# A change to a kernel

A Trainium2 kernel in raw Bass. Each change is traced through the code before it is run; then its result is given, and at the end why.

## The inputs

From the reference program:

~~~python
kernel_name = 'mk_seq_preln_d2_jaxref_r8_b7c2e4'
~~~

The reference program's inputs, by name, type and shape:

~~~text
L0_attn_x: float32 [8, 1024, 128]
L0_attn_Wq: float32 [256, 128]
L0_attn_Wkv_down: float32 [64, 128]
L0_attn_Wk_up: float32 [256, 64]
L0_attn_Wv_up: float32 [256, 64]
L0_attn_Wo: float32 [128, 256]
L0_ffn_gate_w: float32 [14, 128]
L0_ffn_w1: float32 [14, 128, 256]
L0_ffn_b1: float32 [14, 256]
L0_ffn_w2: float32 [14, 256, 128]
L0_ffn_b2: float32 [14, 128]
L1_attn_Wq: float32 [128, 128]
L1_attn_Wk: float32 [128, 128]
L1_attn_Wv: float32 [128, 128]
L1_attn_Wo: float32 [128, 128]
L1_ffn_router_w: float32 [8, 128]
L1_ffn_W1: float32 [8, 128, 512]
L1_ffn_b1: float32 [8, 512]
L1_ffn_W2: float32 [8, 512, 128]
L1_ffn_b2: float32 [8, 128]
~~~

## The kernel

This version passes the check below. Parts that the changes do not touch are left out, as marked.

~~~python
from contextlib import ExitStack
import concourse.bass as bass
from concourse import mybir
F32 = mybir.dt.float32
BF16 = mybir.dt.bfloat16
F16 = mybir.dt.float16
I32 = mybir.dt.int32
U32 = mybir.dt.uint32
ALU = mybir.AluOpType
ACT = mybir.ActivationFunctionType
AX = mybir.AxisListType
P = 128
B, T, D = 8, 1024, 128
NTOK = B * T
TILES = NTOK // P
G = 4
GT = G * P
GROUPS = TILES // G
H0, DH0, LR = 8, 32, 64
HW0 = H0 * DH0
UNITS = B * H0
KT = T // P
HALF = 512
# ... lines 24 to 28 left out
E0, F0 = 14, 256
E1, F1 = 8, 512
BT = 256
REGION = NTOK + BT
# ... lines 33 to 76 left out
def project(nc, c, X, x_in, w, q2, k2, v0, ESCALE):
    with ExitStack() as ctx:
        def sb(name, shape, dt=F32):
            return ctx.enter_context(nc.sbuf_tensor(name, shape, dt))
# ... lines 81 to 92 left out
        p_xT = ctx.enter_context(nc.psum_tensor("pj_pxT", [P, GT], F32))
        p_lat = ctx.enter_context(nc.psum_tensor("pj_plat", [P, GT], F32))
        p_qk = ctx.enter_context(nc.psum_tensor("pj_pqk", [P, 4, GT], F32))
        p_v = ctx.enter_context(nc.psum_tensor("pj_pv", [P, G, HW0], F32))
# ... lines 97 to 105 left out
        def after(g, n=1):
# ... lines 107 to 111 left out
        def from_first(eng, sem, value):
            if not (isinstance(value, int) and value <= 0):
                eng.wait_ge(sem, value)
# ... lines 115 to 155 left out
        def _(pe):
            def turn(g):
# ... lines 158 to 160 left out
                for t in range(G):
                    mm = nc.tensor.transpose(p_xT[:, t * P:(t + 1) * P], xn[:, t, :], c["ident"][:, :])
                mm.then_inc(pxT_d, 1)
            def iteration(g):
                n = number(g)
                if exists(g):
# ... lines 167 to 170 left out
                    for cc in range(2):
                        mm = nc.tensor.matmul(p_qk[:, cc, :], wq[:, cc * P:(cc + 1) * P], xT[:, :], start=True, stop=True)
# ... lines 173 to 175 left out
                    for cc in range(2):
                        mm = nc.tensor.matmul(p_qk[:, 2 + cc, :], wku[:, cc * P:(cc + 1) * P], lat[:, :], start=True, stop=True)
# ... lines 178 to 180 left out
                if exists(g):
                    from_first(pe, v_d, n)
                    for t in range(G):
                        mm = nc.tensor.matmul(p_v[:, t, :], lat[:, t * P:(t + 1) * P], wvu[:, :], start=True, stop=True)
# ... lines 185 to 188 left out
            nc.tensor.matmul(norms[:, 0:HW0 + LR], c["ones"][:, :], squares[:, 0:HW0 + LR], start=True, stop=True)
            nc.tensor.matmul(norms[:, 512:512 + HW0], c["ones"][0:LR, :], squares[0:LR, HW0 + LR:2 * HW0 + LR],
                             start=True, stop=True).then_inc(norms_d, 1)
# ... lines 192 to 196 left out
        def _(act):
# ... lines 198 to 202 left out
            def normalise(g):
# ... lines 204 to 206 left out
                for t in range(G):
                    last = nc.scalar.activation(xn[:, t, :], x_of(g)[:, t, :], ACT.Identity,
# ... lines 209 to 231 left out
        def _(dve):
            def moments(g):
                n = number(g)
                apart(dve, x_arrived[g[1]], (g[0] + 1) * 16, passed)
                for t in range(G):
                    last = nc.vector.bn_stats(stats[:, t, :], x_of(g)[:, t, :])
                last.then_inc(stats_d, 1)
                apart(dve, stats_d, 2 * n + 1, passed)
                for t in range(G):
                    last = nc.vector.bn_aggr(mv[:, t, :], stats[:, t, :])
# ... lines 242 to 265 left out
            def bounds():
                norms = p_v[:, :, :].rearrange("p t w -> p (t w)")
                dve.wait_ge(norms_d, 1)
                nc.vector.tensor_reduce(bound[:, 0:1], norms[:, 0:HW0], AX.X, ALU.max).then_inc(bounds_d, 1)
                nc.vector.tensor_reduce(bound[:, 1:2], norms[:, 512:512 + HW0], AX.X, ALU.max).then_inc(bounds_d, 1)
                nc.vector.tensor_reduce(bound[:, 2:3], norms[:, HW0:HW0 + LR], AX.X, ALU.add).then_inc(bounds_d, 1)
# ... lines 272 to 277 left out
                def step(ins):
                    n[0] += 1
                    ins.then_inc(bounds_d, 1)
                    dve.wait_ge(bounds_d, n[0])
# ... lines 282 to 290 left out
            def iteration(g):
# ... lines 292 to 298 left out
                if exists(g):
# ... lines 300 to 303 left out
                    nc.vector.tensor_copy(vs[:, :, half * G:(half + 1) * G, :].rearrange("p h k d -> p k h d"),
                                          p_v[:, :, :].rearrange("p k (h d) -> p k h d", h=H0)).then_inc(v_d, 1)
# ... lines 306 to 309 left out
            scale_weights()
            groups(dve, iteration, 0)
SLOTS = 4
# ... lines 313 to 320 stand in the diff
def attend(nc, c, X, GATE, SLOT, tabs, q2, k2, v0, o0, inv0, xs, xn0, W0, w, ESCALE):
    with ExitStack() as ctx:
        def sb(name, shape, dt=F32):
            return ctx.enter_context(nc.sbuf_tensor(name, shape, dt))
        sem = semaphores(ctx, nc, "at", True)
        KA, KB = 3 * DH0, 3 * DH0 + 2
        Q = T // 4
        qa = [sb(f"qa{s}", [KB, T], F16) for s in range(SLOTS)]
        ka = [sb(f"ka{s}", [KB, T], F16) for s in range(SLOTS)]
        v = [sb(f"vh{s}", [P, KT, DH0]) for s in range(SLOTS)]
        probs = [sb(f"probs{k}", [P, T]) for k in range(KT)]
        sum_p = [sb(f"sum_p{i}", [P, T]) for i in range(2)]
        halfmax, rowmax = [sb(f"halfmax{i}", [P, KT, 2]) for i in range(2)], sb("rowmax", [P, KT])
        max_hi, max_lo = (sb(n, [KT, P], F16) for n in ("max_hi", "max_lo"))
        od = [sb(f"od{s}", [P, 2, Q]) for s in range(SLOTS)]
# ... lines 336 to 343 stand in the diff
        weights_in = sem("weights_in")
        few_in, inv_stored, last_inv, last_o = (sem(n) for n in ("few_in", "inv_stored", "last_inv", "last_o"))
        inv_in = [sem(f"inv_in{i}") for i in range(2)]
        (ones_d, max_scores, max_read, max_row, max_T, max_parts, max_hi_d, max_in, scores,
         probs_d, pv_d, sum_p_d, den_d, od_d, inv_d, o_d, passed) = (
            sem(f"{n}") for n in ("ones", "max_scores", "max_read", "max_row", "max_T",
                                     "max_parts", "max_hi_d", "max_in", "scores", "probs", "pv",
                                     "sum_p", "den", "od", "inv", "o", "passed"))
        ST, NX, FIRST = KT, 3, 12
        wo, wg, oT = sb("r_wo", [P, 2, D]), sb("r_wg", [P, E0]), [sb(f"r_oT{i}", [P, 2, GT]) for i in range(2)]
        xn = [[sb(f"r_xn{i}{j}", [P, G, D]) for j in range(2)] for i in range(NX)]
# ... lines 355 to 377 stand in the diff
        rows_out = [sem(f"rows_out{i}") for i in range(NX)]
        kept = [sem(f"kept{i}") for i in range(NX)]
        PV0, O0, OD0, INV0, DEN0, SP0, ONE = SLOTS * KT, SLOTS, 2, 2, 3, len(POOL_SUMS) + 1, 1
        LOADS, LAST = 5, UNITS - 1
        block = ctx.enter_context(nc.Block())
        def from_first(eng, sem, value):
            if value > 0:
                eng.wait_ge(sem, value)
        def group_of(T_, g):
            return T_[:, g * GT:(g + 1) * GT].rearrange("p (t d) -> p t d", t=G)
        def sequence(gap, piece):
            b, rest = divmod(gap - FIRST - piece, H0)
            return b if rest == 0 and 0 <= b < B else None
        @block.sync
        def _(sp):
            def load(u):
# ... lines 394 to 398 left out
                sp.dma_start(qa[s][0:2 * DH0, :], parts(q2, slice(0, 1)).broadcast_to([DH0, 2, T])).then_inc(operands_in[s], 16)
# ... lines 400 to 415 left out
            def gather_sums(u):
                apart(sp, od_d, OD0 + u + 1, passed)
                apart(sp, inv_d, INV0 + u - 1, passed)
                sp.dma_start(few[u % 2][:, :], od[u % SLOTS][0:P:DH0, 1, :]).then_inc(few_in, 16)
# ... lines 420 to 422 left out
            def spread_inverses(u):
                apart(sp, inv_stored, ONE + (u + 1) * 16, passed)
                apart(sp, o_d, O0 + u - 1, passed)
                sp.dma_start(inv[u % 2][:, :], inv0[u:u + 1].rearrange("o (j q) -> (o j) q", j=4).unsqueeze(1)
                             .broadcast_to([4, DH0, Q])).then_inc(inv_in[u % 2], 16)
# ... lines 428 to 436 left out
            def keep_rows(b):
                apart(sp, xn_d, 2 * b + 2, passed)
                for i in range(2):
                    sp.dma_start(xn0[:, (2 * b + i) * GT:(2 * b + i + 1) * GT],
                                 xn[b % NX][i][:, :, :].rearrange("p t d -> p (t d)")).then_inc(kept[b % NX], 16)
# ... lines 442 to 453 left out
            sp.dma_start(W0[:, :, W:W + D], w["b2"].unsqueeze(0).broadcast_to([P, E0, D])).then_inc(weights_in, 16)
            load(SLOTS)
            sp.wait_ge(zeros_d, 1)
# ... lines 457 to 481 left out
            sp.wait_ge(tabs_d, 1 + TAIL_STEPS)
            zero_tails(sp, xs, lambda e: zeros[:, :, :], tabs, range(0, E0 // 2), E0, tails_out[0])
            sp.wait_ge(weights_in, (E0 + 4) * 16)
            sp.wait_ge(surplus_out, surplus_of(2, E0) * 16)
            for i in range(NX):
                sp.wait_ge(kept[i], len(range(i, B, NX)) * 32)
            sp.wait_ge(tails_out[0], E0 // 2 * 16)
        @block.gpsimd
        def _(pool):
            def normalise(u):
                pool.wait_ge(inv_in[u % 2], ONE + (u // 2 + 1) * 16)
# ... lines 493 to 503 stand in the diff
            def head(u):
                i = u % 2
                pool.wait_ge(den_d, DEN0 + u - 1)
                for n, k in enumerate(POOL_SUMS):
                    pool.wait_ge(probs_d, u * SCORES + 2 * k + 2)
# ... lines 509 to 518 left out
            pool.wait_ge(ones_d, SLOTS)
            nc.gpsimd.memset(zeros[:, :, :], 0.0).then_inc(zeros_d, 1)
            pool.wait_ge(zeros_d, 1)
            pool.sem_inc(sum_p_d, SP0)
            pool.sem_inc(o_d, O0)
            for u in range(UNITS):
# ... lines 525 to 531 stand in the diff
                pool.wait_ge(rows_out[i], len(range(i, B, NX)) * ST * 2 * 16)
        def max_place(s, n):
            return s * RING + (n if n < TURN else n + 1)
        def max_bank(s, n):
            return p_m[MAX_BANKS[max_place(s, n)]]
        def turn_place(s):
            return (s + 1) % SLOTS * RING + TURN
# ... lines 539 to 543 left out
        def _(pe):
            def max_bank_read(u, place):
                at = place % RING - last_use(MAX_BANKS, place)
                ago, at = (1, at + RING) if at < 0 else (0, at)
# ... lines 548 to 550 left out
                elif u >= ago:
                    pe.wait_ge(max_read, (u - ago) * SCORES + (at if at < TURN else at - 1) + 1)
            def max_half(u, n):
                s = u % SLOTS
                if n == 0:
                    pe.wait_ge(operands_in[s], (u // SLOTS + 1) * LOADS * 16)
                max_bank_read(u, max_place(s, n))
                for j in range(4):
                    mm = nc.tensor.matmul(max_bank(s, n)[j * DH0:(j + 1) * DH0, :],
# ... lines 560 to 562 left out
                mm.then_inc(max_scores, 1)
# ... lines 564 to 568 left out
                nc.tensor.matmul(turn_bank(s)[0:KT, 0:P], rowmax[:, :], c["ident"][:, :], start=True, stop=True,
                                 tile_position=(0, 0)).then_inc(max_T, 1)
            def score(u, k, h):
# ... lines 572 to 578 left out
                for j in range(4):
                    cols = slice(k * P + j * DH0, k * P + (j + 1) * DH0)
                    mm = nc.tensor.matmul(score_bank(s, k, h)[j * DH0:(j + 1) * DH0, :], ka[s][:, cols], qa[s][:, q],
                                          start=True, stop=True, tile_position=(0, j * DH0))
                mm.then_inc(scores, 1)
            def spread(u, col, lhs, rhs, start, stop):
                for j in range(4):
                    mm = nc.tensor.matmul(p_o[u % 2][j * DH0:(j + 1) * DH0, col, :], lhs, rhs[:, j * Q:(j + 1) * Q],
                                          start=start, stop=stop, skip_group_check=True, tile_position=(0, j * DH0))
                return mm
            def values(u, k):
                pe.wait_ge(probs_d, u * SCORES + 2 * k + 2)
                if k == 0:
                    pe.wait_ge(od_d, OD0 + u - 1)
                spread(u, 0, v[u % SLOTS][:, k, :], probs[k], k == 0, k == KT - 1).then_inc(pv_d, 1)
            def denominators(u):
                pe.wait_ge(sum_p_d, SP0 + (u + 1) * len(POOL_SUMS))
                spread(u, 1, c["ones"][:, 0:DH0], sum_p[u % 2], False, False)
                for k in range(len(POOL_SUMS) + 1, KT):
                    last = spread(u, 1, c["ones"][:, 0:DH0], probs[k], False, k == KT - 1)
                last.then_inc(den_d, 1)
# ... lines 600 to 607 left out
            def attention(b, i):
                pe.wait_ge(oT_in[i], (b + 1) * 32)
                if i:
                    pe.wait_ge(x_d, 2 * b + 1)
                else:
# ... lines 613 to 618 stand in the diff
                                              start=(cc == 0), stop=(cc == 1))
                mm.then_inc(y_d, 1)
            def turn(b, i):
                pe.wait_ge(xn_d, 2 * b + i + 1)
                if i:
                    pe.wait_ge(shift_d, 2 * b + 1)
# ... lines 625 to 630 stand in the diff
            def logits(b, i):
                pe.wait_ge(xT_d, 2 * b + i + 1)
                for t in range(G):
                    mm = nc.tensor.matmul(gate_ps[:, t, :], xT[:, t * P:(t + 1) * P], wg[:, :], start=True, stop=True)
                mm.then_inc(gate_d, 1)
            def ranks(b):
                pe.wait_ge(shift_d, 2 * b + 2)
# ... lines 638 to 646 stand in the diff
                    logits(b, 0)
                b = sequence(gap, 6)
                if b is not None:
                    logits(b, 1)
            def behind(gap):
                b = sequence(gap, 0)
                if b == 0:
                    pe.wait_ge(weights_in, (E0 + 4) * 16)
                if b is not None:
                    attention(b, 0)
                b = sequence(gap, 1)
                if b is not None:
                    attention(b, 1)
                b = sequence(gap, 4)
                if b is not None:
                    turn(b, 0)
# ... lines 663 to 669 stand in the diff
            pe.sem_inc(den_d, DEN0)
            pe.wait_ge(ones_d, SLOTS)
            for n in range(SCORES):
                max_half(0, n)
            for n in range(SCORES):
# ... lines 675 to 695 left out
            logits(B - 2, 0)
            turn(B - 2, 1)
            logits(B - 2, 1)
            ranks(B - 2)
            for i in range(2):
                attention(B - 1, i)
            for i in range(2):
# ... lines 703 to 711 stand in the diff
                act.wait_ge(den_d, DEN0 + u + 1)
                act.wait_ge(o_d, O0 + u - SLOTS + 1)
                nc.scalar.copy(od[u % SLOTS][:, :, :], p_o[u % 2][:, :, :]).then_inc(od_d, 1)
# ... lines 715 to 717 left out
            def normalise(b, i, t):
# ... lines 719 to 722 left out
                ins = nc.scalar.activation(xn[b % NX][i][:, t, :], group_of(X, 2 * b + i)[:, t, :], ACT.Identity,
# ... lines 724 to 726 left out
            def copy_turned(b, i):
                act.wait_ge(pxT_d, 2 * b + i + 1)
                nc.scalar.copy(xT[:, :], p_r[:, :]).then_inc(xT_d, 1)
# ... lines 730 to 735 stand in the diff
                    if b is not None:
                        normalise(b, 0, k - 4)
                else:
                    b = sequence(h, 5)
                    if b is not None:
                        normalise(b, 1, k)
                if k == 6:
                    for i in range(2):
                        b = sequence(h, 5 + i)
                        if b is not None:
                            copy_turned(b, i)
# ... lines 747 to 752 stand in the diff
                    if k == 4:
                        b = sequence(u, 4)
                        if b is not None:
# ... lines 756 to 762 left out
                        act.wait_ge(sum_p_d, SP0 + (u - 1) * len(POOL_SUMS) + 1 + (POOL_SUMS.index(k) if k else 0))
                    for h in range(2):
                        act.wait_ge(scores, u * SCORES + 2 * k + h + 1)
                        nc.scalar.activation(probs[k][:, h * HALF:(h + 1) * HALF], score_bank(u % SLOTS, k, h)[:, :], ACT.Exp,
                                             scale=ESCALE[:, 0:1]).then_inc(probs_d, 1)
                    behind_tile(u, k)
            for b in range(B - 2, B):
                roots(b)
                for i in range(2):
                    for t in range(G):
                        normalise(b, i, t)
# ... lines 774 to 779 stand in the diff
        @block.vector
        def _(dve):
            def half_max(u, n):
                dve.wait_ge(max_scores, u * SCORES + n + 1)
                nc.vector.reduce_max(halfmax[u % 2][:, n // 2, n % 2:n % 2 + 1], max_bank(u % SLOTS, n)[:, :], AX.X).then_inc(max_read, 1)
            def row_maxima(u):
                dve.wait_ge(max_read, (u + 1) * SCORES)
                nc.vector.reduce_max(rowmax[:, :], halfmax[u % 2][:, :, :], AX.X).then_inc(max_row, 1)
            def split_maxima(u):
# ... lines 789 to 793 left out
                nc.vector.scalar_tensor_tensor(out=max_lo[:, :], in0=turned, scalar=-1.0 / MAX_UNIT,
                                               in1=max_hi[:, :], op0=ALU.mult, op1=ALU.subtract).then_inc(max_parts, 1)
            def invert(u):
                dve.wait_ge(few_in, ONE + (u + 1) * 16)
                nc.vector.reciprocal(few[u % 2][:, :], few[u % 2][:, :]).then_inc(inv_d, 1)
            def add_attention(b, i):
                g = 2 * b + i
                dve.wait_ge(y_d, g + 1)
                nc.vector.tensor_tensor(group_of(X, g), group_of(X, g), y_ps, ALU.add).then_inc(x_d, 1)
                dve.wait_ge(x_d, g + 1)
                for t in range(G):
                    last = nc.vector.bn_stats(stats[:, i * G + t, :], group_of(X, g)[:, t, :])
                last.then_inc(stats_d, 1)
                dve.wait_ge(stats_d, 2 * g + 1)
                for t in range(G):
                    last = nc.vector.bn_aggr(mv[:, i * G + t, :], stats[:, i * G + t, :])
                last.then_inc(stats_d, 1)
# ... lines 811 to 814 left out
            def scales(b):
                dve.wait_ge(root_d, b + 1)
                nc.vector.reciprocal(rstd[:, :], rstd[:, :]).then_inc(rstd_d, 1)
# ... lines 818 to 820 left out
            def shift_logits(b, i):
                g = 2 * b + i
                dve.wait_ge(gate_d, g + 1)
                nc.vector.tensor_reduce(top[:, :], gate_ps, AX.X, ALU.max).then_inc(top_d, 1)
                dve.wait_ge(top_d, g + 1)
                nc.vector.tensor_tensor(prob[:, i * G:(i + 1) * G, :], gate_ps, top[:, :].unsqueeze(2).broadcast_to([P, G, E0]),
                                        ALU.subtract).then_inc(shift_d, 1)
            def best_two(b):
                dve.wait_ge(exp_d, b + 1)
                nc.vector.tensor_reduce(total[:, :], prob[:, :, :], AX.X, ALU.add).then_inc(choice, 1)
# ... lines 831 to 839 stand in the diff
            def find_experts(b):
                dve.wait_ge(choice, 4 * b + 4)
# ... lines 842 to 886 stand in the diff
                    shift_logits(b, 0)
                b = sequence(gap, 6)
                if b is not None:
                    shift_logits(b, 1)
                b = sequence(gap, 8)
                if b is not None:
                    find_experts(b)
                b = sequence(gap, 1)
                if b is not None:
                    add_attention(b, 0)
                b = sequence(gap, 2)
                if b is not None:
# ... lines 899 to 914 stand in the diff
            def segment(u):
                if u + 1 < UNITS:
                    row_maxima(u + 1)
                for n in range(SCORES):
                    if n == TURN:
                        if u + 1 < UNITS:
                            split_maxima(u + 1)
                        if u >= 2:
                            invert(u - 2)
                        route(u - 1)
                    if u + 2 < UNITS:
# ... lines 926 to 933 stand in the diff
            for n in range(SCORES):
                if n == TURN:
                    split_maxima(0)
                half_max(1, n)
            for u in range(UNITS):
# ... lines 939 to 941 left out
            apart(dve, den_d, DEN0 + UNITS, passed)
            dve.wait_ge(o_d, O0 + UNITS - 2)
            nc.vector.reciprocal(inv[end][:, :], p_o[end][:, 1, :]).then_inc(last_inv, 1)
# ... lines 945 to 954 stand in the diff
                        add_attention(b, i)
                    scales(b)
                for i in range(2):
# ... lines 958 to 974 stand in the diff
        ins.then_inc(done, 1)
        n[0] += 1
        dve.wait_ge(done, n[0])
    R = NTOK // BT
    region = tabs["region"]
    step(nc.vector.tensor_scalar(region[:, :], c["iota"][:, 0:experts], float(REGION), None, ALU.mult))
    step(nc.vector.tensor_tensor(tabs["tail"][:, :], region[:, :], count, ALU.add))
# ... lines 982 to 984 left out
    step(nc.vector.tensor_scalar(cmp[:, 0:R], c["iota"][:, 0:R], float(BT), None, ALU.mult))
# ... lines 986 to 991 left out
    shape = [P, blocks, experts]
    step(nc.vector.tensor_tensor(je, c["iota"][:, 0:blocks].unsqueeze(2).broadcast_to(shape),
                                 upto[:, :].unsqueeze(1).broadcast_to(shape), ALU.is_ge))
# ... lines 995 to 997 left out
    step(nc.vector.tensor_tensor(first[:, :], c["iota"][:, 0:blocks], first[:, :], ALU.subtract))
# ... lines 999 to 1002 left out
def find_rows(nc, dve, tabs, experts, SLOT, done):
    def step(n, ins):
        ins.then_inc(done, 1)
        dve.wait_ge(done, n)
    region, used, upto = tabs["region"], tabs["used"], tabs["upto"]
    slotf, over, jump = tabs["slotf"], tabs["over"], tabs["jump"]
    shape = [P, slotf.shape[1], experts - 1]
    step(1, nc.vector.tensor_tensor(upto[:, :], upto[:, :], used[:, :], ALU.subtract))
# ... lines 1011 to 1023 stand in the diff
    wide = {"cmp": 128, "region": experts, "used": experts, "upto": experts, "zero": experts, "past": blocks, "first": blocks,
            "ge": max(blocks, NTOK // BT) * experts, "live": blocks, "jump": experts - 1, "slotf": slots,
            "moved": slots}
    tabs = {n: ctx.enter_context(nc.sbuf_tensor(f"{name}_{n}", [P, w], F32)) for n, w in wide.items()}
    tabs["over"] = ctx.enter_context(nc.sbuf_tensor(f"{name}_over", [P, slots, experts - 1], F32))
    for n, w in (("row", blocks), ("expert", blocks), ("tail", experts)):
        tabs[n] = ctx.enter_context(nc.sbuf_tensor(f"{name}_{n}", [P, w], I32))
# ... lines 1031 to 1039 left out
def experts(nc, c, name, odd, E, F, act_fn, tabs, blocks, surplus, weights, xs, ys, named, kept=()):
    with ExitStack() as ctx:
        def sb(n, shape, dt=F32):
            return ctx.enter_context(nc.sbuf_tensor(f"{name}_{n}", shape, dt))
        sem = semaphores(ctx, nc, name, odd)
        def ps(n, shape):
            return ctx.enter_context(nc.psum_tensor(f"{name}_{n}", shape, F32))
# ... lines 1047 to 1068 left out
        def turn(pe, j, s, q):
            pe.wait_ge(rows_in[s], (q + 1) * 16)
            for t in range(NT):
                mm = nc.tensor.transpose(p_xT[s % 2][:, t * P:(t + 1) * P], xb[s][:, t, 0:D], c["ident"][:, :])
            mm.then_inc(pxT_d, 1)
        def hidden(pe, j, s, q):
            pe.wait_ge(taken, j + 1)
            pe.wait_ge(xT_d, j + 1)
            for f in range(NF):
                mm = nc.tensor.matmul(p_h[s % 2][:, f, :], w1[s][:, f * P:(f + 1) * P], xT[s % 2][:, :], start=True, stop=True)
            mm.then_inc(ph_d, 1)
        def outputs(pe, j, s, q):
            pe.wait_ge(h_d, j + 1)
            pe.wait_ge(y_d, Y0 + j - 1)
            for t in range(NT):
                for f in range(NF):
                    mm = nc.tensor.matmul(p_y[s % 2][:, t * P:(t + 1) * P], h[s % 2][:, f, t * P:(t + 1) * P], w2[s][:, f, :],
# ... lines 1086 to 1091 left out
        def activate(act, j, s, q):
            act.wait_ge(ph_d, PH0 + j + 1)
            act.wait_ge(py_d, PY0 + j - 1)
            for f in range(NF):
                last = nc.scalar.activation(h[s % 2][:, f, :], p_h[s % 2][:, f, :], act_fn, bias=b1[s][:, f:f + 1])
# ... lines 1097 to 1135 left out
            def step(r, k):
                for offset, part in parts:
                    m = k + offset
                    part(eng, r * AHEAD + m, m % AHEAD, r + m // AHEAD)
# ... lines 1140 to 1209 left out
def linear(nc, c, X, XN, GATE, SLOT, BESTP, HOT, W1, w, ys):
    with ExitStack() as ctx:
        def sb(name, shape, dt=F32):
            return ctx.enter_context(nc.sbuf_tensor(f"ln_{name}", shape, dt))
        sem = semaphores(ctx, nc, "ln", True)
        def ps(name, shape):
            return ctx.enter_context(nc.psum_tensor(f"ln_{name}", shape, F32))
        wqkv, wo, wr = sb("wqkv", [P, 3 * D]), sb("wo", [P, D]), sb("wr", [P, E1])
        slot = [sb(f"slot{i}", [P, G * 2], I32) for i in range(2)]
# ... lines 1219 to 1231 left out
        top, total = sb("top", [P, G]), sb("total", [P, G])
        shifted, prob, rank = (sb(n, [P, G, E1]) for n in ("shifted", "prob", "rank"))
# ... lines 1234 to 1238 left out
        S = {n: sem(n) for n in (
            "w_in", "ones", "mask", "x_a", "x_c", "stats_a", "stats_c", "root_a", "root_c",
            "rstd_a", "rstd_c", "xn_a", "xn_c", "pxT_a", "pxT_c", "xT_a", "xT_c", "qkv", "qk", "v", "pqT", "qT",
            "kc", "kv", "st", "raw", "state", "cum", "prev", "prod", "o", "poT", "oT", "y", "kept", "logits", "shift",
            "exp", "passed", "w1_in", "moe", "clip", "den", "num", "sum", "eps", "slots", "gated", "top", "router")}
# ... lines 1244 to 1246 left out
        def after(g, n=1):
# ... lines 1248 to 1252 left out
        def from_first(eng, name, value):
            if not (isinstance(value, int) and value <= 0):
                eng.wait_ge(S[name], value)
# ... lines 1256 to 1357 left out
                    mm = nc.tensor.transpose(p_T[:, t * P:(t + 1) * P], src[:, t, :], c["ident"][:, :])
# ... lines 1359 to 1375 left out
                nc.tensor.transpose(p_T[:, 0:P], qk[t % 2][:, 0:D], c["ident"][:, :]).then_inc(S["pqT"], 1)
# ... lines 1377 to 1600 left out
                nc.vector.tensor_reduce(top[:, :], logits, AX.X, ALU.max).then_inc(S["top"], 1)
# ... lines 1602 to 1650 left out
            nc.vector.tensor_scalar(order[:, :], c["iota"][:, 0:E1], -1.0, float(E1), ALU.mult, ALU.add).then_inc(S["eps"], 1)
# ... lines 1652 to 1654 left out
def capacity(nc, c, X, XN, BESTP, HOT, tabs, xs):
    with ExitStack() as ctx:
        def sb(name, shape, dt=F32):
            return ctx.enter_context(nc.sbuf_tensor(f"cp_{name}", shape, dt))
        sem = semaphores(ctx, nc, "cp", False)
        ET = [P, E1, TILES]
        p_of, place, tiles_before, reset = (sb(n, ET) for n in ("p_of", "place", "before", "reset"))
        cmp, equal, keep = (sb(n, ET, F16) for n in ("cmp", "equal", "keep"))
        count, level, room, start, zero, first_of = (sb(n, [P, E1]) for n in ("count", "level", "room", "start", "zero", "first_of"))
        SPLIT = P // E1
        PER = NTOK // SPLIT
        own, stri, ones = (sb(n, [P, P], F16) for n in ("own", "stri", "ones"))
        turned, probs, above = sb("turned", [P, E1 // 2, P]), sb("probs", [P, PER]), sb("above", [P, PER])
        trial, rise, base = (sb(n, [P, 1]) for n in ("trial", "rise", "base_"))
        part = sb("part", [P, 1], F16)
        slotf, token = sb("slotf", [P, TILES]), sb("token", [P, TILES])
        R = 4
        xn = [sb(f"xn{s}", [P, G, 2 * D + 1]) for s in range(R)]
        slot = [sb(f"slot{s}", [P, G], I32) for s in range(R)]
        zeros = sb("zeros", [P, E1 + surplus_of(1, E1), BT // P, 2 * D + 1])
        p_count = ctx.enter_context(nc.psum_tensor("cp_p_count", [P, 512], F32))
        p_turned = ctx.enter_context(nc.psum_tensor("cp_p_turned", [P, E1 // 2, P], F32))
# ... lines 1677 to 1679 left out
            sem(n) for n in ("step", "counted", "total", "loop", "ranks", "slots", "copied", "surplus_out", "tails_out", "passed"))
        own_d, hot_d, pturned_d, turned_d, probs_in, tried, level_d, kept_d = (
            sem(n) for n in ("own", "hot", "pturned", "turned", "probs_in", "tried", "level", "kept"))
        tokens_d, sent, masks_d = sem("tokens"), sem("sent"), sem("masks")
        rows_out = [sem(f"rows_out{s}") for s in range(R)]
# ... lines 1685 to 1691 left out
                mm = nc.tensor.transpose(p_turned[:, b, :], p_of[:, 2 * b:2 * b + 2, :].rearrange("p e t -> p (e t)"), c["ident"][:, :])
# ... lines 1693 to 1698 left out
            nc.tensor.matmul(p_count[:, 0:E1], c["ones"][:, :], level[:, :], start=True, stop=True).then_inc(total_d, 1)
            pe.wait_ge(counted, 1)
            nc.tensor.matmul(p_count[:, 0:E1], c["ones"][:, :], count[:, :], start=True, stop=True).then_inc(total_d, 1)
# ... lines 1702 to 1709 left out
            def step(ins):
                n[0] += 1
                ins.then_inc(step_d, 1)
                dve.wait_ge(step_d, n[0])
# ... lines 1714 to 1716 left out
            step(nc.vector.tensor_scalar(start[:, :], c["iota"][:, 0:E1], float(REGION), None, ALU.mult))
# ... lines 1718 to 1823 left out
def program(nc, a, out, upto=99):
    with ExitStack() as ctx:
        def sb(n, shape, dt=F32):
            return ctx.enter_context(nc.sbuf_tensor(n, shape, dt))
        def dram(n, shape, dt=F32):
            return nc.dram_tensor(n, shape, dt, kind="Internal").ap()
        c = {n: sb(f"c_{n}", [P, P]) for n in ("ident", "tri", "stri", "ones", "iota")}
        X = sb("X", [P, TILES * D])
# ... lines 1832 to 1834 left out
        GATE, SLOT = sb("GATE", [P, TILES * 2]), sb("SLOT", [P, TILES * 2], I32)
# ... lines 1836 to 1884 left out
~~~

## The check

Each version is built for the chip and then run in the instruction-level simulator with its race detector on. The run must end, and the outputs must be finite and agree with the reference within bounds. A version can fail by a data race, a semaphore race, a deadlock, NaN or inf, wrong values, a read of memory that it has not written, or a refusal by the build. The simulator fills memory that was never written with NaN and refuses most reads of bytes that still belong to an earlier tile.

## Change 1, to the kernel above

~~~diff
--- before.py
+++ after.py
@@ -313,8 +313,8 @@
 TURN = 4
 SCORES = 2 * KT
 RING = SCORES + 1
-SCORE_BANKS = tuple(i % 3 for i in range(SLOTS * SCORES - 4)) + (0, 1, 0, 2)
-MAX_BANKS = tuple(i % 2 for i in range(SLOTS * RING))
+SCORE_BANKS = tuple(i % 2 for i in range(SLOTS * SCORES))
+MAX_BANKS = tuple(i % 3 for i in range(SLOTS * RING))
 POOL_SUMS = (1, 2, 3, 4)
 def last_use(banks, i):
     return next(d for d in range(1, len(banks)) if banks[i - d] == banks[i])
@@ -336,8 +336,8 @@
         few = [sb(f"few{i}", [P, KT]) for i in range(2)]
         inv = [sb(f"inverse{i}", [P, Q]) for i in range(2)]
         ot = [sb(f"ot{i}", [P, Q]) for i in range(2)]
-        p_s = [ctx.enter_context(nc.psum_tensor(f"p_s{i}", [P, HALF], F32)) for i in range(3)]
-        p_m = [ctx.enter_context(nc.psum_tensor(f"p_m{i}", [P, HALF], F32)) for i in range(2)]
+        p_s = [ctx.enter_context(nc.psum_tensor(f"p_s{i}", [P, HALF], F32)) for i in range(2)]
+        p_m = [ctx.enter_context(nc.psum_tensor(f"p_m{i}", [P, HALF], F32)) for i in range(3)]
         p_o = [ctx.enter_context(nc.psum_tensor(f"p_o{i}", [P, 2, Q], F32)) for i in range(2)]
         operands_in = [sem(f"operands_in{s}") for s in range(SLOTS)]
         o_out = [sem(f"o_out{i}") for i in range(2)]
@@ -355,23 +355,21 @@
         slot = [sb(f"r_slot{i}", [P, ST * 2], I32) for i in range(NX)]
         stats, mv, rstd, shift = sb("r_stats", [P, ST, 6]), sb("r_mv", [P, ST, 2]), sb("r_rstd", [P, ST]), sb("r_shift", [P, ST])
         xT = sb("r_xT", [P, GT])
-        top, total, prob = sb("r_top", [P, G]), sb("r_total", [P, ST]), sb("r_prob", [P, ST, E0])
+        top, total, sums, prob = sb("r_top", [P, G]), sb("r_total", [P, ST]), sb("r_sums", [P, TILES]), sb("r_prob", [P, ST, E0])
         best, at = sb("r_best", [P, ST, 8]), sb("r_at", [P, ST, 8], U32)
-        atf, slotf = sb("r_atf", [P, ST, 2]), sb("r_slotf", [P, ST, 2])
-        hot, both = sb("r_hot", [P, ST, 2, E0]), sb("r_both", [P, ST, E0])
-        seen = sb("r_seen", [P, ST + 1, E0])
-        now, start = sb("r_now", [P, E0]), sb("r_start", [P, E0])
-        place, placed = sb("r_place", [P, ST, E0]), sb("r_placed", [P, ST, 2, E0])
+        hot, both = sb("r_hot", [P, 2, ST, E0]), sb("r_both", [P, ST, E0])
+        now, start, base = sb("r_now", [P, E0]), sb("r_start", [P, E0]), sb("r_base", [P, E0])
+        placed = sb("r_placed", [P, 2, ST, E0])
         zeros = sb("r_zeros", [P, BT // P, D])
         p_r = ctx.enter_context(nc.psum_tensor("p_r", [P, HALF], F32))
         y_ps = p_r[:, :].rearrange("p (t d) -> p t d", t=G)
         gate_ps = p_r[:, 0:G * E0].rearrange("p (t e) -> p t e", e=E0)
-        pos_ps = p_r[:, 0:ST * E0].rearrange("p (t e) -> p t e", e=E0)
+        pos_ps = p_r[:, 0:(ST + 1) * E0].rearrange("p (t e) -> p t e", e=E0)
         (y_d, x_d, stats_d, var_d, root_d, rstd_d, xn_d, pxT_d, xT_d, gate_d, top_d, shift_d, exp_d,
-         choice, best_d, hot_d, seen_d, now_d, pos_d, pos_read, places, slot_d, noted, gates_d, count_d, tabs_d, zeros_d, set_d,
+         choice, best_d, hot_d, pos_d, pos_read, base_d, places, slot_d, gates_d, tabs_d, zeros_d, set_d,
          surplus_out, found) = (
             sem(n) for n in ("y", "x", "stats", "var", "root", "rstd", "xn", "pxT", "xT", "gate", "top", "shift", "exp",
-                             "choice", "best", "hot", "seen", "now", "pos", "pos_read", "places", "slot", "noted", "gates", "count",
+                             "choice", "best", "hot", "pos", "pos_read", "base", "places", "slot", "gates",
                              "tabs", "zeros", "set", "surplus_out", "found"))
         tails_out = [sem(f"tails_out{i}") for i in range(2)]
         oT_in = [sem(f"oT_in{i}") for i in range(2)]
@@ -493,11 +491,14 @@
                 pool.wait_ge(o_out[u % 2], ONE + u // 2 * 16)
                 nc.gpsimd.tensor_tensor(ot[u % 2][:, :], od[u % SLOTS][:, 0, :], inv[u % 2][:, :], ALU.mult).then_inc(o_d, 1)
             def scatter(h, half):
-                b = next((m for m in range(B) if 0 <= h - FIRST - 14 - m * H0 < H0), None)
+                b = next((m for m in range(B) if 0 <= h - FIRST - 13 - m * H0 < H0), None)
                 if b is None:
                     return
-                n = 2 * (h - FIRST - 14 - b * H0) + half
+                n = 2 * (h - FIRST - 13 - b * H0) + half
                 i, t, k = n // 8, n // 2 % G, n % 2
+                if n == 0:
+                    pool.wait_ge(places, 2 * b + 2)
+                    nc.gpsimd.tensor_copy(slot[b % NX][:, :], tabs["slotf"][:, b * ST * 2:(b + 1) * ST * 2]).then_inc(slot_d, 1)
                 apart(pool, slot_d, b + 1, passed)
                 pool.indirect_dma_start(xs[:, :], bass.IndirectOffsetOnAxis(ap=slot[b % NX][:, n:n + 1], axis=0),
                                         xn[b % NX][i][:, t, :], None).then_inc(rows_out[b % NX], 16)
@@ -525,7 +526,7 @@
                 head(u)
             for u in range(UNITS - 3, LAST):
                 normalise(u)
-            for h in range(UNITS, FIRST + 14 + B * H0):
+            for h in range(UNITS, FIRST + 13 + B * H0):
                 for half in range(2):
                     scatter(h, half)
             for i in range(NX):
@@ -613,6 +614,7 @@
                     from_first(pe, shift_d, 2 * b)
                 if b == B - 1:
                     pe.wait_ge(pos_read, B - 1)
+                    pe.wait_ge(base_d, B - 1)
                 for t in range(G):
                     for cc in range(2):
                         mm = nc.tensor.matmul(y_ps[:, t, :], oT[i][:, cc, t * P:(t + 1) * P], wo[:, cc, :],
@@ -625,6 +627,7 @@
                 else:
                     pe.wait_ge(x_d, 2 * b + 2)
                     from_first(pe, pos_read, b)
+                    from_first(pe, base_d, b)
                 for t in range(G):
                     mm = nc.tensor.transpose(p_r[:, t * P:(t + 1) * P], xn[b % NX][i][:, t, :], c["ident"][:, :])
                 mm.then_inc(pxT_d, 1)
@@ -638,9 +641,14 @@
                 if b + 1 < B - 1:
                     pe.wait_ge(x_d, 2 * b + 4)
                 pe.wait_ge(hot_d, b + 1)
-                pe.wait_ge(seen_d, (b + 1) * ST)
-                nc.tensor.matmul(pos_ps, c["stri"][:, :], both[:, :, :], start=True, stop=False)
-                nc.tensor.matmul(pos_ps, c["ones"][:, :], seen[:, 0:ST, :], start=False, stop=True).then_inc(pos_d, 1)
+                from_first(pe, base_d, b)
+                nc.tensor.matmul(pos_ps, c["ident"][:, :], base[:, :].unsqueeze(1).broadcast_to([P, ST + 1, E0]),
+                                 start=True, stop=False, skip_group_check=True)
+                nc.tensor.matmul(pos_ps[:, 0:ST, :], c["stri"][:, :], both[:, :, :], start=False, stop=False, skip_group_check=True)
+                for t in range(ST):
+                    mm = nc.tensor.matmul(pos_ps[:, t + 1:ST + 1, :], c["ones"][:, :], both[:, t:t + 1, :].broadcast_to([P, ST - t, E0]),
+                                          start=False, stop=(t == ST - 1), skip_group_check=True)
+                mm.then_inc(pos_d, 1)
             def in_front(gap):
                 b = sequence(gap, 5)
                 if b is not None:
@@ -663,7 +671,7 @@
                 b = sequence(gap, 5)
                 if b is not None:
                     turn(b, 1)
-                b = sequence(gap, 11)
+                b = sequence(gap, 10)
                 if b is not None:
                     ranks(b)
             pe.sem_inc(pv_d, PV0)
@@ -703,9 +711,6 @@
                 turn(B - 1, i)
                 logits(B - 1, i)
             ranks(B - 1)
-            pe.wait_ge(pos_read, B)
-            pe.wait_ge(seen_d, B * ST + 1)
-            nc.tensor.matmul(p_r[:, 0:E0], c["ones"][:, :], seen[:, 0, :], start=True, stop=True).then_inc(count_d, 1)
         @block.scalar
         def _(act):
             def keep_outputs(u):
@@ -730,6 +735,12 @@
             def exponentials(b):
                 act.wait_ge(shift_d, 2 * b + 2)
                 nc.scalar.activation(prob[:, :, :], prob[:, :, :], ACT.Exp).then_inc(exp_d, 1)
+            def keep_bests(b):
+                act.wait_ge(choice, 4 * b + 4)
+                nc.scalar.copy(GATE[:, b * ST * 2:(b + 1) * ST * 2].rearrange("p (t k) -> p t k", k=2), best[:, :, 0:2]).then_inc(gates_d, 1)
+            def keep_base(b):
+                act.wait_ge(pos_d, b + 1)
+                nc.scalar.copy(base[:, :], pos_ps[:, ST, :]).then_inc(base_d, 1)
             def behind_tile(h, k):
                 if k >= 4:
                     b = sequence(h, 4)
@@ -747,6 +758,12 @@
                     b = sequence(h, 7)
                     if b is not None:
                         exponentials(b)
+                    b = sequence(h, 9)
+                    if b is not None:
+                        keep_bests(b)
+                    b = sequence(h, 11)
+                    if b is not None:
+                        keep_base(b)
             act.sem_inc(od_d, OD0)
             for u in range(UNITS):
                 for k in range(KT):
@@ -774,6 +791,8 @@
                 for i in range(2):
                     copy_turned(b, i)
                 exponentials(b)
+                keep_bests(b)
+                keep_base(b)
             act.wait_ge(tabs_d, 1 + TAIL_STEPS)
             zero_tails(act, xs, lambda e: zeros[:, :, :], tabs, range(E0 // 2, E0), E0, tails_out[1])
             act.wait_ge(tails_out[1], (E0 - E0 // 2) * 16)
@@ -831,9 +850,11 @@
                 dve.wait_ge(choice, 4 * b + 1)
                 nc.vector.reciprocal(total[:, :], total[:, :]).then_inc(choice, 1)
                 dve.wait_ge(choice, 4 * b + 2)
-                nc.vector.tensor_tensor(prob[:, :, :], prob[:, :, :], total[:, :].unsqueeze(2).broadcast_to([P, ST, E0]),
-                                        ALU.mult).then_inc(choice, 1)
+                nc.vector.scalar_tensor_tensor(out=prob[:, :, :], in0=prob[:, :, :], scalar=1.0,
+                                               in1=total[:, :].unsqueeze(2).broadcast_to([P, ST, E0]),
+                                               op0=ALU.mult, op1=ALU.mult).then_inc(choice, 1)
                 dve.wait_ge(choice, 4 * b + 3)
+                from_first(dve, gates_d, b)
                 for t in range(ST):
                     last = nc.vector.max(best[:, t, :], prob[:, t, :])
                 last.then_inc(choice, 1)
@@ -842,45 +863,33 @@
                 for t in range(ST):
                     last = nc.vector.max_index(at[:, t, :], best[:, t, :], prob[:, t, :])
                 last.then_inc(best_d, 1)
-                dve.wait_ge(best_d, 3 * b + 1)
-                nc.vector.tensor_copy(atf[:, :, :], at[:, :, 0:2]).then_inc(best_d, 1)
-                dve.wait_ge(best_d, 3 * b + 2)
-                nc.vector.tensor_tensor(hot[:, :, :, :], c["iota"][:, 0:E0].unsqueeze(1).unsqueeze(1).broadcast_to([P, ST, 2, E0]),
-                                        atf[:, :, :].unsqueeze(3).broadcast_to([P, ST, 2, E0]), ALU.is_equal).then_inc(best_d, 1)
-                dve.wait_ge(best_d, 3 * b + 3)
+                dve.wait_ge(best_d, 2 * b + 1)
+                for k in range(2):
+                    last = nc.vector.scalar_tensor_tensor(out=hot[:, k, :, :], in0=at[:, :, k].unsqueeze(2).broadcast_to([P, ST, E0]), scalar=1.0,
+                                                          in1=c["iota"][:, 0:E0].unsqueeze(1).broadcast_to([P, ST, E0]),
+                                                          op0=ALU.mult, op1=ALU.is_equal)
+                last.then_inc(best_d, 1)
+                dve.wait_ge(best_d, 2 * b + 2)
                 from_first(dve, pos_d, b)
-                nc.vector.tensor_tensor(both[:, :, :], hot[:, :, 0, :], hot[:, :, 1, :], ALU.add).then_inc(hot_d, 1)
-            def count_tiles(b):
-                dve.wait_ge(hot_d, b + 1)
-                from_first(dve, now_d, b)
-                from_first(dve, pos_d, b)
-                nc.vector.tensor_copy(seen[:, 0, :], seen[:, ST, :]).then_inc(seen_d, 1)
-                for t in range(ST - 1):
-                    dve.wait_ge(seen_d, b * ST + t + 1)
-                    nc.vector.tensor_tensor(seen[:, t + 1, :], seen[:, t, :], both[:, t, :], ALU.add).then_inc(seen_d, 1)
-                dve.wait_ge(seen_d, (b + 1) * ST)
-                nc.vector.tensor_tensor(seen[:, ST, :], seen[:, ST - 1, :], both[:, ST - 1, :], ALU.add).then_inc(now_d, 1)
+                nc.vector.scalar_tensor_tensor(out=both[:, :, :], in0=hot[:, 0, :, :], scalar=1.0, in1=hot[:, 1, :, :],
+                                               op0=ALU.mult, op1=ALU.add).then_inc(hot_d, 1)
             def find_slots(b):
                 dve.wait_ge(pos_d, b + 1)
-                nc.vector.tensor_tensor(place[:, :, :], pos_ps, start[:, :].unsqueeze(1).broadcast_to([P, ST, E0]), ALU.add).then_inc(pos_read, 1)
+                nc.vector.tensor_tensor(placed[:, :, :, :], hot[:, :, :, :],
+                                        pos_ps[:, 0:ST, :].unsqueeze(1).broadcast_to([P, 2, ST, E0]), ALU.mult).then_inc(pos_read, 1)
                 dve.wait_ge(pos_read, b + 1)
-                nc.vector.tensor_tensor(placed[:, :, :, :], hot[:, :, :, :], place[:, :, :].unsqueeze(2).broadcast_to([P, ST, 2, E0]),
-                                        ALU.mult).then_inc(places, 1)
-                dve.wait_ge(places, 2 * b + 1)
-                nc.vector.tensor_reduce(slotf[:, :, :], placed[:, :, :, :], AX.X, ALU.add).then_inc(places, 1)
-                dve.wait_ge(places, 2 * b + 2)
-                from_first(dve, rows_out[b % NX], b // NX * ST * 2 * 16)
-                nc.vector.tensor_copy(slot[b % NX][:, :], slotf[:, :, :].rearrange("p t k -> p (t k)")).then_inc(slot_d, 1)
-                nc.vector.tensor_copy(SLOT[:, b * ST * 2:(b + 1) * ST * 2], slotf[:, :, :].rearrange("p t k -> p (t k)")).then_inc(noted, 1)
-            def gates(b):
-                nc.vector.tensor_tensor(total[:, :], best[:, :, 0], best[:, :, 1], ALU.add).then_inc(gates_d, 1)
-                dve.wait_ge(gates_d, 3 * b + 1)
-                nc.vector.tensor_scalar(total[:, :], total[:, :], 1e-10, None, ALU.max).then_inc(gates_d, 1)
-                dve.wait_ge(gates_d, 3 * b + 2)
-                nc.vector.reciprocal(total[:, :], total[:, :]).then_inc(gates_d, 1)
-                dve.wait_ge(gates_d, 3 * b + 3)
-                nc.vector.tensor_tensor(GATE[:, b * ST * 2:(b + 1) * ST * 2].rearrange("p (t k) -> p t k", k=2), best[:, :, 0:2],
-                                        total[:, :].unsqueeze(2).broadcast_to([P, ST, 2]), ALU.mult)
+                nc.vector.tensor_reduce(tabs["slotf"][:, b * ST * 2:(b + 1) * ST * 2].rearrange("p (t k) -> p k t", k=2), placed[:, :, :, :],
+                                        AX.X, ALU.add).then_inc(places, 2)
+            def gates():
+                pairs = GATE[:, :].rearrange("p (t k) -> p t k", k=2)
+                dve.wait_ge(gates_d, B)
+                nc.vector.tensor_tensor(sums[:, :], pairs[:, :, 0], pairs[:, :, 1], ALU.add).then_inc(gates_d, 1)
+                dve.wait_ge(gates_d, B + 1)
+                nc.vector.tensor_scalar(sums[:, :], sums[:, :], 1e-10, None, ALU.max).then_inc(gates_d, 1)
+                dve.wait_ge(gates_d, B + 2)
+                nc.vector.reciprocal(sums[:, :], sums[:, :]).then_inc(gates_d, 1)
+                dve.wait_ge(gates_d, B + 3)
+                nc.vector.tensor_tensor(pairs, pairs, sums[:, :].unsqueeze(2).broadcast_to([P, TILES, 2]), ALU.mult)
             def route(gap):
                 b = sequence(gap, 5)
                 if b is not None:
@@ -899,16 +908,10 @@
                     add_attention(b, 1)
                 b = sequence(gap, 11)
                 if b is not None:
-                    count_tiles(b)
+                    find_slots(b)
                 b = sequence(gap, 3)
                 if b is not None:
                     scales(b)
-                b = sequence(gap, 12)
-                if b is not None:
-                    find_slots(b)
-                b = sequence(gap, 13)
-                if b is not None:
-                    gates(b)
                 b = sequence(gap, 7)
                 if b is not None:
                     best_two(b)
@@ -926,8 +929,7 @@
                         half_max(u + 2, n)
             dve.sem_inc(inv_d, INV0)
             nc.vector.tensor_scalar(start[:, :], c["iota"][:, 0:E0], float(REGION), None, ALU.mult).then_inc(set_d, 1)
-            nc.vector.memset(seen[:, :, :], 0.0).then_inc(set_d, 1)
-            dve.wait_ge(set_d, 2)
+            nc.vector.tensor_scalar(base[:, :], c["iota"][:, 0:E0], float(REGION), None, ALU.mult).then_inc(set_d, 1)
             for n in range(SCORES):
                 half_max(0, n)
             row_maxima(0)
@@ -945,10 +947,8 @@
             dve.wait_ge(last_inv, 1)
             dve.wait_ge(o_out[end], ONE + (UNITS // 2 - 1) * 16)
             nc.vector.tensor_tensor(ot[end][:, :], p_o[end][:, 0, :], inv[end][:, :], ALU.mult).then_inc(last_o, 1)
-            count_tiles(B - 3)
+            find_slots(B - 3)
             scales(B - 2)
-            find_slots(B - 3)
-            gates(B - 3)
             for b in range(B - 2, B):
                 if b == B - 1:
                     for i in range(2):
@@ -958,17 +958,16 @@
                     shift_logits(b, i)
                 best_two(b)
                 find_experts(b)
-                count_tiles(b)
                 find_slots(b)
-                gates(b)
-            dve.wait_ge(now_d, B)
-            nc.vector.tensor_copy(seen[:, 0, :], seen[:, ST, :]).then_inc(seen_d, 1)
-            dve.wait_ge(count_d, 1)
-            nc.vector.tensor_copy(now[:, :], p_r[:, 0:E0]).then_inc(tabs_d, 1)
+            dve.wait_ge(set_d, 2)
+            dve.wait_ge(base_d, B)
+            nc.vector.tensor_tensor(now[:, :], base[:, :], start[:, :], ALU.subtract).then_inc(tabs_d, 1)
             dve.wait_ge(tabs_d, 1)
             block_table(nc, dve, c, now[:, :], E0, blocks_of(2, E0), tabs, tabs_d, 1)
-            dve.wait_ge(noted, B)
+            dve.wait_ge(places, 2 * B)
+            dve.wait_ge(slot_d, B)
             find_rows(nc, dve, tabs, E0, SLOT[:, :], found)
+            gates()
 def block_table(nc, dve, c, count, experts, blocks, tabs, done, n0):
     n = [n0]
     def step(ins):
@@ -1011,13 +1010,12 @@
     step(2, nc.vector.scalar_tensor_tensor(out=upto[:, :], in0=upto[:, :], scalar=float(BT), in1=region[:, :],
                                            op0=ALU.mult, op1=ALU.subtract))
     step(3, nc.vector.tensor_tensor(jump[:, :], upto[:, 1:experts], upto[:, 0:experts - 1], ALU.subtract))
-    step(4, nc.vector.tensor_copy(slotf[:, :], SLOT))
-    step(5, nc.vector.tensor_tensor(over[:, :, :], slotf[:, :].unsqueeze(2).broadcast_to(shape),
+    step(4, nc.vector.tensor_tensor(over[:, :, :], slotf[:, :].unsqueeze(2).broadcast_to(shape),
                                     region[:, 1:experts].unsqueeze(1).broadcast_to(shape), ALU.is_ge))
-    step(6, nc.vector.tensor_tensor(over[:, :, :], over[:, :, :], jump[:, :].unsqueeze(1).broadcast_to(shape), ALU.mult))
-    step(7, nc.vector.tensor_reduce(tabs["moved"][:, :], over[:, :, :], AX.X, ALU.add))
-    step(8, nc.vector.tensor_tensor(slotf[:, :], slotf[:, :], tabs["moved"][:, :], ALU.add))
-    step(9, nc.vector.tensor_copy(SLOT, slotf[:, :]))
+    step(5, nc.vector.tensor_tensor(over[:, :, :], over[:, :, :], jump[:, :].unsqueeze(1).broadcast_to(shape), ALU.mult))
+    step(6, nc.vector.tensor_reduce(tabs["moved"][:, :], over[:, :, :], AX.X, ALU.add))
+    step(7, nc.vector.tensor_tensor(slotf[:, :], slotf[:, :], tabs["moved"][:, :], ALU.add))
+    step(8, nc.vector.tensor_copy(SLOT, slotf[:, :]))
 TAIL_STEPS = 2
 def tables(ctx, nc, name, choices, experts):
     blocks, slots = blocks_of(choices, experts), choices * TILES
~~~

### Trace

1. The hunks, in order:
 - `SCORE_BANKS` becomes `i % 2` over 64 places, and `MAX_BANKS` becomes `i % 3` over 68.
 - `p_s` has two banks and `p_m` three.
 - Router buffers: `sums` and `base` are new, `hot`/`placed` become `[P, 2, ST, E0]`, and `seen`, `place`, `atf`, `slotf` and several semaphores go. `pos_ps` grows to nine groups of 14 columns.
 - Pool `scatter` starts at piece 13 and makes `slot` itself.
 - PE: extra `base_d` waits, a ten-matmul `ranks` at piece 10, and no final count matmul.
 - ACT: `keep_bests` and `keep_base`.
 - DVE: `best_two`, `find_experts`, `find_slots` and `gates` are rewritten, `count_tiles` is removed, and the set-up wait moves to the end.
 - `find_rows` loses its copy from `SLOT`.

2. PSUM space: 2 `p_s` + 3 `p_m` + 2 `p_o` (2 x 256 fp32 = 2 KiB each) + `p_r` = 8 banks, exactly the eight that exist.

3. Does the 68-place ring break at its wrap? Place 67 has bank 1, 66 bank 0, 65 bank 2. `last_use` gives 2 for place 0 (at 15, ago 1), 2 for place 1 (at 16), 5 for place 2 (at 14) and 3 for place 3. A middle place such as 7 looks back to 4, the turn place. `max_bank_read` computes its wait from these distances, so the irregular wrap is covered. Place 7 now meets the turn where place 6 did; that branch is left out, but it is keyed on the place.

4. Do two score banks deadlock? `score(u,k,h)` presumably waits for the exponential two places back; its wait lines and the PE unit loop are left out. ACT needs only the printed `scores` for this tile, plus waits on earlier values. No printed line shows a cycle.

5. `ranks(b)`: `base` through `ident` starts all 126 columns. `stri` adds into columns 0:112. For t = 0, `both[:, 0]` goes to groups 1..8, which is 8 groups against a broadcast of `ST - 0` = 8. For t = 3 it is groups 4..8, 5 against 5. For t = 7 it is group 8, 1 against 1. Group 8 ends as base plus all eight tiles. Only the first matmul has start, and by the Trainium skill's PSUM page the later ones add where the bits are set. The arithmetic is right.

6. Who writes `base` before `ranks(0)`, where `from_first(pe, base_d, 0)` waits for nothing? DVE writes it at set-up, and PE waits for `hot_d` 1, set by a much later DVE instruction behind many semaphore waits. The PSUM page calls the VectorE queue strict FIFO. ACT overwrites `base` only after `pos_d` b + 1, and `ranks(b + 1)` waits for `base_d` b + 1.

7. `p_r` reuse: `ranks(b)` at piece 10 waits `x_d` 2b + 4, which is `add_attention(b + 1, 1)` at route piece 2 of b + 1, the same gap. `attention(b, 1)` already waits on `add_attention(b, 0)` at its own gap, so the relation is not a new kind. `turn(b + 1, 0)` then waits both `pos_read` and `base_d` at b + 1. In the tail, `attention(B - 1, 0)` waits both at 7, supplied by `find_slots(6)` and `keep_base(6)`.

8. Loop ends: route reaches gap 62, so piece 11 of b = 5 (gap 63) is the explicit `find_slots(B - 3)`. ACT reaches h = 63 and runs `keep_base(5)` in its loop. `ranks(5)` falls at gap 62. Whether the unseen PE tail treats gap 63 by a call of `behind` is left out.

9. Slots: the removed `rows_out` wait protected `slot[b % NX]` from batch b - 3's scatters. Does Pool's copy overwrite offsets in use? The same DMAs read `xn[b % NX]`, which `normalise(b)` overwrites; its waits (719 to 722) are left out, but that order is needed for xn itself. Pool waits `places` 2b + 2, downstream of `normalise(b)`, `turn`, `logits` and `ranks`. That chain also covers `slot`, if the left-out wait is on `rows_out`.

10. Values: `placed` multiplies a one-hot by region start plus rank, and the reduce writes `[P, k, t]` through a `p k t` view, matching `n = 2t + k`. `.then_inc(places, 2)` gives 2b + 2. `find_rows` changes `slotf` in place only after `places` 16 and `slot_d` 8, so Pool's last copy has finished. `now = base - start` gives the counts.

11. `find_experts`: `best_d` reaches 2b + 1, then 2b + 2. `at` is U32 below 14, which VectorE converts exactly by the Trainium skill's VectorE page. `both` waits `pos_d` b. `best` is protected by `gates_d` b before the next maximum, and the final `gates` waits for `gates_d` 8 before reading ACT's eight copies. `sums` is written before it is read.

12. Do ACT and DVE meet in `p_r`? Both `keep_base(b)` and `find_slots(b)` wait only for `pos_d` b + 1. Mid-loop, ACT reads at piece 11, k = 6, and DVE a unit later, behind max scores that PE issues after exponentials, so they are probably apart. In the tail, for b = 6 and 7, `keep_base` follows `keep_bests` and `find_slots` follows `find_experts`; nothing orders the two reads. The Trainium skill's PSUM page says that ScalarE and VectorE reads of one bank and quadrant collide on the chip. The bytes differ (group 8 against 0..7) and neither writes, so memory contents cannot depend on the order. Whether the check counts two reads is not settled by the printed text.

13. Weighing: counts, accumulation, operands and loop ends agree. The riskiest new access is ACT's read of group 8 beside DVE's read of the same bank; later writers are held by `base_d` and `pos_read`. A read pair is not a data race in the ordinary sense, so passing is somewhat more likely, with a bank conflict as the main alternative.

Verdict before the run: it passes the check (chance of passing: 60 in 100).

### Result

The version failed with a data race.

~~~text
PsumBankConflict: PSUM bank conflict (core 0): Activation READ(p_r) and the earlier DVE READ(p_r) both use PSUM bank 7, partitions 0-31, and nothing orders them: the earlier instruction is DVE instruction #1865 and engine Activation is only synchronized with DVE instructions through #1864.
Prior Instruction I-26204 : DVE TensorTensor wait:S[at_pos]>=7 out=[dt.float32@r_placed_set:[[224, 128], [1, 224]]] in=[dt.float32@r_hot_set:[[224, 128], [1, 224]], dt.float32@p_r_set:[[512, 128], [0, 2], [1, 112]]] op=AluOpType.mult  update:S[at_pos_read]++1
Current Instruction I-22931 : ACT TensorCopy wait:S[at_pos]>=7 out=[dt.float32@r_base_set:[[14, 128], [1, 14]]] in=[dt.float32@p_r_set+112:[[512, 128], [1, 14]]]  update:S[at_base]++1
~~~

## Trying a fix

Step 12 found it. ACT's `keep_base(6)` and DVE's `find_slots(6)` both wait only for `at_pos` 7, and DVE's #1865 read of bank 7 is one past #1864. `find_slots` should wait for `base_d`; making ACT wait for DVE's later segment would likely deadlock.

~~~diff
--- before.py
+++ after.py
@@ -876,4 +876,5 @@
             def find_slots(b):
                 dve.wait_ge(pos_d, b + 1)
+                dve.wait_ge(base_d, b + 1)
                 nc.vector.tensor_tensor(placed[:, :, :, :], hot[:, :, :, :],
                                         pos_ps[:, 0:ST, :].unsqueeze(1).broadcast_to([P, 2, ST, E0]), ALU.mult).then_inc(pos_read, 1)
~~~

`base_d` b + 1 marks the end of ACT's read, so DVE's read follows it for every b, in the loop and the tail. `keep_base(b)` needs only `pos_d`, so the wait adds no direct cycle; `best_two` already waits for ACT's `exponentials` at the same unit offset. Counts are unchanged and no space is added. The main risk is a hidden fault in the unexecuted end, such as slot or gate ordering. Chance of passing: 84 in 100.

The patched version passed the check.

The run confirms that DVE's read after ACT's, by `base_d`, satisfies the check; the patched version was not run on a chip. The patch cures the fault and keeps the whole change, giving up any overlap of the two reads. PE's waits for `base_d` beside `pos_read` are now implied by it, but harmless. That the opposite order would likely deadlock is a guess resting on left-out PE lines.

## Why change 1 failed

The deciding rule comes from the Trainium skill's PSUM page: two engines may not use one bank and quadrant at the same time, reads against reads included, whichever columns they touch. Before the change DVE alone read `pos_ps`, so its own queue kept the reads apart.

On the chip a run can go wrong: the page measures `PSUM_COLLISION`, status 1004 and mostly wrong data for overlapping ScalarE and VectorE reads.

The trace in hindsight. Step 12 found the exact pair and batch ("for b = 6 and 7 ... nothing orders the two reads"), but step 13 discounted it: "A read pair is not a data race in the ordinary sense". That assumed a byte-wise meaning of race. The PSUM page that step 12 cited includes reads against reads, and the check reports such an unordered pair as a data race.

Step 12's "memory contents cannot depend on the order" misses the harm: on the chip the values read can themselves be wrong, and ACT's would go into `base`.

Its mid-loop "probably apart" was left unproved, since the PE lines that would join the two reads are left out. The patched version need not rely on it: its wait stands inside `find_slots` and so covers every batch.

To carry over. When a PSUM read moves to a second engine, check that each access of one engine and each of the other, read or write, are ordered by a wait for completion, direct or through a chain of waits, per bank and 32-partition quadrant. Disjoint columns, or a shared wait on the producing matmul, do not order the two reads.
